# A change to a kernel

A Trainium2 kernel in Tile for eight cores. Each change is traced through the code before it is run; then its result is given, and at the end why.

## The inputs

From the reference program:

~~~python
kernel_name = 'mk_adaln_d2_jaxref_r8_f9ac0c'
~~~

The reference program's inputs, by name, type and shape, before any split over the cores:

~~~text
L0_attn_J: bfloat16 [4, 1024, 128]
L0_attn_W_Q: bfloat16 [128, 128]
L0_attn_W_K: bfloat16 [128, 128]
L0_attn_gamma: bfloat16 [128]
L0_attn_beta: bfloat16 [128]
L0_ffn_gate_w: bfloat16 [8, 128]
L0_ffn_gate_b: bfloat16 [8]
L0_ffn_w1: bfloat16 [8, 128, 512]
L0_ffn_b1: bfloat16 [8, 512]
L0_ffn_w2: bfloat16 [8, 512, 128]
L0_ffn_b2: bfloat16 [8, 128]
L0_c: bfloat16 [4, 128]
L0_wmod: bfloat16 [128, 768]
L1_attn_W_emb: bfloat16 [2048, 128]
L1_attn_W_anchor: bfloat16 [64, 64]
L1_attn_W_out: bfloat16 [128, 1024]
L1_attn_b_out: bfloat16 [128]
L1_ffn_w1_w: bfloat16 [512, 128]
L1_ffn_w1_s: bfloat16 [512]
L1_ffn_w2_w: bfloat16 [512, 128]
L1_ffn_w2_s: bfloat16 [512]
L1_ffn_h1_w: bfloat16 [512, 512]
L1_ffn_h1_s: bfloat16 [512]
L1_ffn_h2_w: bfloat16 [512, 512]
L1_ffn_h2_s: bfloat16 [512]
L1_ffn_w3_w: bfloat16 [128, 512]
L1_ffn_w3_s: bfloat16 [128]
L1_c: bfloat16 [4, 128]
L1_wmod: bfloat16 [128, 768]
~~~

## The kernel

This version passes the check below. Parts that the changes do not touch are left out, as marked.

~~~python
import math
from contextlib import ExitStack
import concourse.bass as bass
import concourse.tile as tile
from concourse import mybir
from concourse.libnrt import PhysicalAddress, get_dma_mask_from_physical, logical_to_physical_core_id
from concourse.masks import make_identity
F32 = mybir.dt.float32
BF16 = mybir.dt.bfloat16
ALU = mybir.AluOpType
ACTF = mybir.ActivationFunctionType
AX = mybir.AxisListType
EPS = 1e-5
GROUP = [list(range(8))]
DEL = 0.125
CST = 1.0 / (128.0 * DEL)
def input_shard_spec():
    ab = ("core_a", "core_b")
    return {
        "L0_attn_J": (ab, "hbm", None),
        "L0_c": (ab, None),
        "L1_c": (ab, None),
    }
def kernel(tc: tile.TileContext, ins: dict, outs: list) -> None:
    nc = tc.nc
    with ExitStack() as es:
        es.enter_context(nc.allow_low_precision("bf16 activations"))
        es.enter_context(nc.allow_non_contiguous_dma("small loads"))
        cp = es.enter_context(tc.tile_pool(name="const", bufs=1))
        wp = es.enter_context(tc.tile_pool(name="work", bufs=1))
        sp = es.enter_context(tc.tile_pool(name="small", bufs=2))
        rp = es.enter_context(tc.tile_pool(name="rot", bufs=3))
        ps = es.enter_context(tc.tile_pool(name="psum", bufs=1, space=bass.MemoryType.PSUM))
        V, A, G, P = nc.vector, nc.scalar, nc.gpsimd, nc.tensor
        def py():
            return ps.tile([128, 512], F32, name="py", bufs=8)
        def pyb():
            return ps.tile([128, 1024], BF16, name="py", bufs=8)
        def sc_(a, b):
            return slice(a * b, a * b + b)
        J = ins["L0_attn_J"]
        crow = cp.tile([1, 2, 128], BF16, name="crow")
        wmod = [cp.tile([128, 768], BF16, name=f"wmod{l}") for l in range(2)]
        A.dma_start(out=crow[:, 0, :], in_=ins["L0_c"][:, :])
        A.dma_start(out=wmod[0][:], in_=ins["L0_wmod"][:, :])
        S_ = nc.sync
        x0 = wp.tile([128, 4, 128], BF16, name="x0")
        S_.dma_start(out=x0[:], in_=J[0, :, :].rearrange("(p t) d -> p t d", t=4))
        wq = cp.tile([128, 128], BF16, name="wq")
        wk = cp.tile([128, 128], BF16, name="wk")
        S_.dma_start(out=wq[:], in_=ins["L0_attn_W_Q"][:, :])
        S_.dma_start(out=wk[:], in_=ins["L0_attn_W_K"][:, :])
        stageA = cp.tile([42, 128], BF16, name="stageA")
        stageB = cp.tile([18, 128], BF16, name="stageB")
        row = lambda k: ins[k][:].rearrange("(c p) -> c p", p=128)
        S_.dma_start(out=stageA[0:1, :], in_=row("L0_attn_gamma"))
        S_.dma_start(out=stageA[1:2, :], in_=row("L0_attn_beta"))
        S_.dma_start(out=crow[:, 1, :], in_=ins["L1_c"][:, :])
        S_.dma_start(out=stageA[2:10, :], in_=ins["L0_ffn_gate_w"][:, :])
        S_.dma_start(out=stageA[10:42, :], in_=ins["L0_ffn_b1"][:, :].rearrange("e (c p) -> (e c) p", p=128))
        S_.dma_start(out=wmod[1][:], in_=ins["L1_wmod"][:, :])
        wanc = cp.tile([64, 64], BF16, name="wanc")
        S_.dma_start(out=wanc[:], in_=ins["L1_attn_W_anchor"][:, :])
        gbr = cp.tile([1, 8], BF16, name="gbr")
        S_.dma_start(out=gbr[:], in_=ins["L0_ffn_gate_b"][:].rearrange("(o d) -> o d", o=1))
        wemb = cp.tile([128, 16, 128], BF16, name="wemb")
        wembr = ins["L1_attn_W_emb"][:, :].rearrange("(k p) c -> p k c", p=128)
        S_.dma_start(out=wemb[:, 0:8, :], in_=wembr[:, 0:8, :])
        wout = cp.tile([128, 1024], BF16, name="wout")
        S_.dma_start(out=wout[:], in_=ins["L1_attn_W_out"][:, :])
        S_.dma_start(out=wemb[:, 8:16, :], in_=wembr[:, 8:16, :])
        W1 = cp.tile([128, 8, 512], BF16, name="W1")
        for e in range(0, 8, 4):
            S_.dma_start(out=W1[:, e : e + 4, :], in_=ins["L0_ffn_w1"][e : e + 4, :, :].rearrange("e d h -> d e h"))
        W2 = cp.tile([128, 8, 4, 128], BF16, name="W2")
        for e in range(0, 8, 4):
            S_.dma_start(out=W2[:, e : e + 4, :, :].rearrange("p e c d -> p (e c) d"),
                         in_=ins["L0_ffn_w2"][e : e + 4, :, :].rearrange("e (c p) d -> p (e c) d", p=128))
        b2 = cp.tile([8, 128], BF16, name="b2")
        S_.dma_start(out=b2[:], in_=ins["L0_ffn_b2"][:, :])
        S_.dma_start(out=stageB[0:1, :], in_=row("L1_attn_b_out"))
        S_.dma_start(out=stageB[1:2, :], in_=row("L1_ffn_w3_s"))
        for i, k in enumerate(["w1_s", "w2_s", "h1_s", "h2_s"]):
            S_.dma_start(out=stageB[2 + 4 * i : 6 + 4 * i, :], in_=row("L1_ffn_" + k))
        fw = cp.tile([128, 2, 4, 128], BF16, name="fw")
        fh = cp.tile([128, 2, 4, 512], BF16, name="fh")
        fw3 = cp.tile([128, 512], BF16, name="fw3")
        for i, k in enumerate(["w1_w", "w2_w"]):
            S_.dma_start(out=fw[:, i, :, :], in_=ins["L1_ffn_" + k][:, :].rearrange("(c p) i -> p c i", p=128))
        for i, k in enumerate(["h1_w", "h2_w"]):
            S_.dma_start(out=fh[:, i, :, :], in_=ins["L1_ffn_" + k][:, :].rearrange("(c p) i -> p c i", p=128))
        S_.dma_start(out=fw3[:], in_=ins["L1_ffn_w3_w"][:, :])
        ones = cp.tile([128, 512], BF16, name="ones")
        V.memset(ones[:], 1.0)
        one11 = cp.tile([1, 1], BF16, name="one11")
        V.memset(one11[:], 1.0)
        warm = cp.tile([1, 1], F32, name="warm")
        A.activation(warm[:], one11[:], ACTF.Gelu)
        ident = cp.tile([128, 128], BF16, name="ident")
        make_identity(nc, ident[:])
        mhalf = cp.tile([128, 8], F32, name="mhalf")
        G.memset(mhalf[:], -0.5)
        ebase = cp.tile([128, 4], F32, name="ebase")
        G.memset(ebase[:], math.e)
        cst_c = cp.tile([128, 1], BF16, name="cst_c")
        V.memset(cst_c[:], CST)
        wab = cp.tile([128, 128], BF16, name="wab")
        G.memset(wab[:], 0.0)
        nms = [cp.tile([128, 128], BF16, name=f"nm{t}") for t in range(4)]
        for t in range(4):
            G.memset(nms[t][:], 0.0)
        iota8 = cp.tile([128, 8], F32, name="iota8")
        G.iota(iota8[:], pattern=[[1, 8]], base=0, channel_multiplier=0, allow_small_or_imprecise_dtypes=True)
        sel = cp.tile([128, 16, 64], BF16, name="sel")
        Cm = cp.tile([128, 128], BF16, name="Cm")
        V.tensor_scalar(Cm[:], ident[:], 1.0, -1.0 / 128.0, ALU.mult, ALU.add)
        def heat(ap, n):
            for _ in range(n):
                P.matmul(ap, lhsT=ones[:, 0:128], rhs=ones[:], start=True, stop=True)
        def bt(ap, n):
            return ap.unsqueeze(1).to_broadcast([128, n, 128])
        def run(*lists):
            lists = [list(l) for l in lists]
            while any(lists):
                for l in lists:
                    if l:
                        l.pop(0)()
        def mods_pe(l):
            cl = py()
            P.matmul(cl[:, 6:7], lhsT=crow[:, l, :], rhs=one11[:], start=True, stop=True)
            th = sp.tile([128, 1], F32, name="th")
            A.activation(th[:], cl[:, 6:7], ACTF.Tanh, scale=0.5)
            scf = sp.tile([128, 1], F32, name="scf")
            sc = sp.tile([128, 2], BF16, name="sc")
            ops = [lambda: V.scalar_tensor_tensor(scf[:], in0=th[:], scalar=1.0, in1=cl[:, 6:7], op0=ALU.add, op1=ALU.mult),
                   lambda: V.tensor_copy(sc[:, 0:1], scf[:]),
                   lambda: V.tensor_tensor(sc[:, 1:2], scf[:], sc[:, 0:1], ALU.subtract)]
            return cl, sc, ops
        def mods_mm(l, cl, sc):
            for j in range(6):
                for s_ in range(2):
                    P.matmul(cl[:, j : j + 1], lhsT=wmod[l][:, sc_(j, 128)], rhs=sc[:, s_ : s_ + 1],
                             start=(s_ == 0), stop=(s_ == 1))
        def mods_cols(l, cl):
            mc = cp.tile([128, 6], F32, name=f"mc{l}")
            D = cp.tile([128, 2], F32, name=f"D{l}")
            o = cp.tile([128, 1], F32, name=f"o{l}")
            m = cp.tile([128, 128], BF16, name=f"MTa{l}")
            ops = [lambda: V.tensor_scalar(mc[:], cl[:, 0:6], 0.5, None, ALU.mult),
                   lambda: V.tensor_scalar(D[:], mc[:, 1::3], 1.0, None, ALU.add),
                   lambda: V.scalar_tensor_tensor(o[:], in0=D[:, 0:1], scalar=-DEL, in1=mc[:, 0:1], op0=ALU.mult,
                                                  op1=ALU.add),
                   lambda: V.tensor_scalar(o[:], o[:], CST, None, ALU.mult),
                   lambda: V.tensor_scalar(m[:], ident[:], D[:, 0:1], o[:], ALU.mult, ALU.add)]
            return mc, D, m, ops
        def clampg(mc, l):
            src = mc[:, 2::3]
            sg = sp.tile([128, 2], F32, name="sg")
            g = cp.tile([128, 2], F32, name=f"g{l}")
            ops = [lambda: V.tensor_scalar(sg[:], src, 0.0, 2.0, ALU.is_ge, ALU.mult),
                   lambda: V.tensor_scalar(sg[:], sg[:], -1.0, None, ALU.add),
                   lambda: V.tensor_tensor(g[:], src, sg[:], ALU.mult),
                   lambda: V.scalar_tensor_tensor(g[:], in0=g[:], scalar=0.25, in1=sg[:], op0=ALU.max, op1=ALU.mult)]
            return g, ops
        class LN:
            def __init__(self, T, name, src):
                t_ = lambda n, w: sp.tile([128] + w, F32, name=n + name, bufs=1)
                self.st, self.mv, self.ve, self.rs, self.nb = (t_("st_", [T, 6]), t_("mv_", [T, 2]), t_("ve_", [T]),
                                                               t_("rs_", [T]), t_("nb_", [T]))
                self.src = src
            def stats(self, a, b):
                bn = lambda t: lambda: V.bn_stats(self.st[:, t, :], self.src(t))
                ag = lambda t: lambda: V.bn_aggr(self.mv[:, t, :], self.st[:, t, :])
                def fin():
                    V.tensor_scalar(self.ve[:, a:b], self.mv[:, a:b, 1], EPS, None, ALU.add)
                    G.tensor_tensor(self.rs[:, a:b], self.ve[:, a:b], mhalf[:, 0 : b - a], ALU.pow)
                return [bn(t) for t in range(a, b)] + [ag(t) for t in range(a, b)] + [fin]
            def shift(self, a, b):
                return [lambda: V.scalar_tensor_tensor(self.nb[:, a:b], in0=self.mv[:, a:b, 0], scalar=-1.0,
                                                       in1=self.rs[:, a:b], op0=ALU.mult, op1=ALU.mult),
                        lambda: V.tensor_scalar(self.nb[:, a:b], self.nb[:, a:b], DEL, None, ALU.add)]
            def shifted(self, out, t):
                V.tensor_scalar(out, self.src(t), self.rs[:, t : t + 1], self.nb[:, t : t + 1], ALU.mult, ALU.add)
            def plain(self, out, t):
                V.tensor_scalar(out, self.src(t), self.mv[:, t, 0:1], self.rs[:, t : t + 1], ALU.subtract, ALU.mult)
        ET = mybir.EngineType
        order = ExitStack()
        order.enter_context(tc.manual_schedule(engines={ET.PE, ET.Activation, ET.DVE, ET.Pool}))
        cl0, sc0, ops = mods_pe(0)
# ... lines 190 to 194 left out
        BT = wp.tile([128, 128], BF16, name="BT")
        A.copy(BT[:], BT_p[:, 0:128])
        mc0, D0, MTa0, ops = mods_cols(0, cl0)
        run(L0.stats(2, 4), ops)
        g0, ops2 = clampg(mc0, 0)
        h0 = wp.tile([128, 4, 128], BF16, name="h0")
        hs = lambda a, b: [lambda t=t: L0.shifted(h0[:, t, :], t) for t in range(a, b)]
        MmB = wp.tile([128, 256], BF16, name="MmB")
# ... lines 203 to 209 left out
        Z2 = wp.tile([128, 128], BF16, name="Z2")
# ... lines 211 to 213 left out
        CMT = wp.tile([128, 128], BF16, name="CMT")
        A.copy(CMT[:], CM_p[:, 0:128])
        A.copy(Mm, Mm_p[:, 0:128])
        X = wp.tile([128, 128], BF16, name="X")
# ... lines 218 to 225 left out
        Gs = [wp.tile([128, 128], BF16, name=f"Gs{i}") for i in range(2)]
        V.tensor_copy(Gs[0][:], G_p[:, 0:128])
        def pair_swap(dsts, srcs):
            with tc.collective(replica_groups=GROUP, alternate_barrier_sems=True, shared_outs=[d[:] for d in dsts],
                               sems=len(dsts)) as cc:
                for arm in tc.SwitchCoreId([ET.Pool], n=128):
                    peer = PhysicalAddress.from_phys(logical_to_physical_core_id(arm.logical ^ 1, arm.node_id_4),
                                                     node_id=arm.node_id_4)
                    for q, (d, s_) in enumerate(zip(dsts, srcs)):
                        cc.remote_dma(d[:], s_[:], remote_sem=cc.sems[q], pid=peer.pnc, routing_id=peer.rid,
                                      dma_engine_mask=0xFFFF)
                for q, d in enumerate(dsts):
                    cc.wait_inc(cc.sems[q], 16, acquire=[d[:]])
        pair_swap(Gs[1:], Gs[:1])
        h0T = wp.tile([128, 512], BF16, name="h0T")
        A.copy(h0T[:], hT_p[:, 0:512])
        stT_p = pyb()
        P.transpose(stT_p[:, 0:42], stageA[:], ident[0:42, 0:42])
        cols = cp.tile([128, 42], F32, name="cols")
        A.copy(cols[:], stT_p[:, 0:42])
        gwT = cp.tile([128, 8], BF16, name="gwT")
        A.copy(gwT[:], stT_p[:, 2:10])
        HX_p = py()
        P.matmul(HX_p[:], lhsT=X[:], rhs=h0T[:], start=True, stop=True)
        gc = sp.tile([128, 2], F32, name="gc")
        dg0 = cp.tile([128, 3, 128], BF16, name="dg0")
        V.tensor_scalar(gc[:], cols[:, 0:2], g0[:, 0:1], None, ALU.mult)
        for i, s_ in enumerate((gc[:, 0:1], gc[:, 1:2], g0[:, 1:2])):
            V.tensor_scalar(dg0[:, i, :], ident[:], s_, None, ALU.mult)
        M2_p = py()
        P.matmul(M2_p[:, 0:128], lhsT=CMT[:], rhs=dg0[:, 0, :], start=True, stop=True)
        HXT = wp.tile([128, 512], BF16, name="HXT")
        A.copy(HXT[:], HX_p[:])
        A.copy(MmB[:, 128:256], M2_p[:, 0:128])
        cl1, sc1, ops = mods_pe(1)
        run(ops)
        mods_mm(1, cl1, sc1)
        mc1, D1, MTa1, ops = mods_cols(1, cl1)
        xf_p = py()
        P.matmul(xf_p[:], lhsT=ident[:], rhs=x0[:].rearrange("p t d -> p (t d)"), start=True, stop=False)
        P.matmul(xf_p[:], lhsT=ones[:, 0:128], rhs=bt(dg0[:, 1, :], 4), start=False, stop=True)
        xf = wp.tile([128, 512], F32, name="xf")
        A.copy(xf[:], xf_p[:])
        Jn, Jc = py(), py()
        def jpart(dst, lhs, rhs, first):
            for t in range(4):
                P.matmul(dst[:, sc_(t, 128)], lhsT=lhs[:, sc_(t, 128)], rhs=rhs, start=(first and t == 0),
                         stop=(not first and t == 3), skip_group_check=True)
        jpart(Jn, h0T, Mm, True)
        jpart(Jc, h0T, MmB[:, 128:256], True)
        GM_p = py()
        P.matmul(GM_p[:, 0:256], lhsT=Gs[0][:], rhs=MmB[:], start=True, stop=False)
        P.matmul(GM_p[:, 0:256], lhsT=Gs[1][:], rhs=MmB[:], start=False, stop=True)
        run(ops)
        g1, ops2 = clampg(mc1, 1)
        run(ops2)
        GM = wp.tile([128, 128], BF16, name="GM")
        V.tensor_copy(GM[:], GM_p[:, 0:128])
        jpart(Jn, HXT, GM[:], False)
        GMc = wp.tile([128, 128], BF16, name="GMc")
        A.copy(GMc[:], GM_p[:, 128:256])
        jpart(Jc, HXT, GMc[:], False)
        rw_p = py()
        P.matmul(rw_p[:, 0:128], lhsT=ones[:, 0:128], rhs=dg0[:, 2, :], start=True, stop=True)
        gb0h = cp.tile([128, 128], BF16, name="gb0h")
        A.copy(gb0h[:], rw_p[:, 0:128])
        dga1 = cp.tile([128, 128], BF16, name="dga1")
        Wc0 = cp.tile([128, 1024], BF16, name="Wc0")
        Wc = cp.tile([128, 1024], BF16, name="Wc")
        woT = cp.tile([128, 8, 128], BF16, name="woT")
        U0 = cp.tile([128, 16, 128], BF16, name="U0")
        U = cp.tile([128, 16, 128], BF16, name="U")
        def prep_wab():
            wa_p = pyb()
            P.transpose(wa_p[0:64, 0:64], wanc[:], ident[0:64, 0:64])
            P.transpose(wa_p[64:128, 64:128], wanc[:], ident[0:64, 0:64])
            A.mul(wab[0:64, 0:64], wa_p[0:64, 0:64], 0.125)
            A.mul(wab[64:128, 64:128], wa_p[64:128, 64:128], 0.125)
        def prep_wc0(i):
            u = py()
            for k in range(4):
                P.matmul(u[:, sc_(k, 128)], lhsT=wemb[:, i * 4 + k, :], rhs=wab[:], start=True, stop=True)
            A.copy(Wc0[:, sc_(i, 512)], u[:])
        def prep_wc(i):
            u = py()
            P.matmul(u[:], lhsT=MTa1[:], rhs=Wc0[:, sc_(i, 512)], start=True, stop=True)
            A.copy(Wc[:, sc_(i, 512)], u[:])
        def prep_wo(i):
            u = py()
            for k in range(4):
                P.matmul(u[:, sc_(k, 128)], lhsT=wout[:, sc_(i * 4 + k, 128)], rhs=dga1[:], start=True, stop=True)
            A.copy(woT[:, sc_(i, 4), :].rearrange("p k o -> p (k o)"), u[:])
        def prep_u0(i, q):
            u = py()
            for k in range(4):
                h = i * 8 + k * 2 + q
                r = sc_(q, 64)
                P.matmul(u[:, sc_(k, 128)], lhsT=wemb[r, 8 + h // 2, :], rhs=woT[r, h // 2, :], start=True, stop=True)
            A.copy(U0[:, i * 8 + q : i * 8 + q + 7 : 2, :], u[:].rearrange("p (k o) -> p k o", k=4))
        def prep_u(i):
            u = py()
            P.matmul(u[:], lhsT=MTa1[:], rhs=U0[:, sc_(i, 4), :].rearrange("p k o -> p (k o)"), start=True, stop=True)
            A.copy(U[:, sc_(i, 4), :].rearrange("p k o -> p (k o)"), u[:])
        Lb = LN(4, "b", lambda t: Jn[:, sc_(t, 128)])
        x1 = wp.tile([128, 4, 128], F32, name="x1")
        Lc = LN(4, "c", lambda t: x1[:, t, :])
        xn1 = wp.tile([128, 4, 128], BF16, name="xn1")
        h1T = wp.tile([128, 512], BF16, name="h1T")
        def resid(t):
            V.scalar_tensor_tensor(x1[:, t, :], in0=Jc[:, sc_(t, 128)], scalar=Lb.rs[:, t : t + 1], in1=xf[:, sc_(t, 128)],
                                   op0=ALU.mult, op1=ALU.add)
        prep_wab()
        dga = lambda: V.tensor_scalar(dga1[:], ident[:], g1[:, 0:1], None, ALU.mult)
        rs_ = lambda a, b: [lambda t=t: resid(t) for t in range(a, b)]
        run(Lb.stats(0, 2))
        prep_wc0(0)
        prep_wc0(1)
        run(Lb.stats(2, 4), [dga])
        prep_wo(0)
        prep_wo(1)
        run(rs_(0, 2))
        run(Lc.stats(0, 2))
        prep_u0(0, 0)
        prep_u0(0, 1)
        prep_u0(1, 0)
        prep_u0(1, 1)
        run(rs_(2, 4))
        run(Lc.stats(2, 4))
        prep_wc(0)
        prep_wc(1)
        prep_u(0)
        prep_u(1)
        tp = [pyb(), pyb()]
        for i in range(2):
            for t in (2 * i, 2 * i + 1):
                Lc.plain(xn1[:, t, :], t)
                P.transpose(tp[i][:, sc_(t % 2, 128)], xn1[:, t, :], ident[:])
        for i in range(2):
            V.tensor_scalar(h1T[:, sc_(i, 256)], tp[i][:, 0:256], D0[:, 1:2], mc0[:, 3:4], ALU.mult, ALU.add)
        prep_u(2)
        prep_u(3)
        W2s = cp.tile([128, 32, 128], BF16, name="W2s")
        def scale_w2(e):
            G.tensor_tensor(W2s[:, sc_(e, 4), :], W2[:, e, :, :], bt(gb0h[:], 4), ALU.mult)
        gss = [None] * 8
        def up(e, c):
            if c == 0:
                gss[e] = rp.tile([128, 4, 512], BF16, name="gs", bufs=4)
            u = py()
            P.matmul(u[:], lhsT=W1[:, e, sc_(c, 128)], rhs=h1T[:], start=True, stop=True)
            A.activation(gss[e][:, c, :], u[:], ACTF.Gelu, bias=cols[:, 10 + e * 4 + c : 11 + e * 4 + c])
        for c in range(4):
            up(0, c)
# ... lines 379 to 386 left out
        g = sp.tile([128, 4, 8], F32, name="g")
        V.tensor_copy(g[:], g_p[:, 0:32].rearrange("p (t e) -> p t e", t=4))
        top = sp.tile([128, 4, 8], F32, name="top")
        idx = sp.tile([128, 4, 8], mybir.dt.uint32, name="idx")
        for t in range(4):
            V.max(top[:, t, :], g[:, t, :])
        dd = sp.tile([128, 4], F32, name="dd")
        V.tensor_tensor(dd[:], top[:, :, 1], top[:, :, 0], ALU.subtract)
        ex = sp.tile([128, 4], F32, name="ex")
        G.tensor_tensor(ex[:], ebase[:], dd[:], ALU.pow)
        for e in range(2, 8):
            scale_w2(e)
        G.memset(sel[:], 1.0)
        G.affine_select(out=sel[:], in_=sel[:], pattern=[[1, 16], [0, 64]], compare_op=ALU.is_equal, fill=0.0,
                        base=0, channel_multiplier=-1)
        b2s = cp.tile([8, 128], BF16, name="b2s")
        V.tensor_tensor(b2s[:], b2[:], gb0h[0:8, :], ALU.mult)
        for t in range(4):
            V.max_index(idx[:, t, :], top[:, t, :], g[:, t, :])
        idf = sp.tile([128, 4, 8], F32, name="idf")
        V.tensor_copy(idf[:], idx[:])
        w01 = sp.tile([128, 4, 2], F32, name="w01")
        V.tensor_scalar(w01[:, :, 0], ex[:], 1.0, None, ALU.add)
        V.reciprocal(w01[:, :, 0], w01[:, :, 0])
        V.tensor_tensor(w01[:, :, 1], ex[:], w01[:, :, 0], ALU.mult)
        wt = wp.tile([128, 4, 8], F32, name="wt")
        wt2 = wp.tile([128, 4, 8], F32, name="wt2")
        for w_, j in ((wt, 0), (wt2, 1)):
            V.tensor_tensor(w_[:], iota8[:].unsqueeze(1).to_broadcast([128, 4, 8]),
                            idf[:, :, j : j + 1].to_broadcast([128, 4, 8]), ALU.is_equal)
            V.tensor_tensor(w_[:], w_[:], w01[:, :, j : j + 1].to_broadcast([128, 4, 8]), ALU.mult)
        V.tensor_tensor(wt[:], wt[:], wt2[:], ALU.add)
        wtb = wp.tile([128, 4, 8], BF16, name="wtb")
        V.tensor_copy(wtb[:], wt[:])
        x2 = wp.tile([128, 4, 128], F32, name="x2")
        Ld = LN(4, "d", lambda t: x2[:, t, :])
        def down_mm(e, y, ts):
            for t in ts:
                for c in range(4):
                    P.matmul(y[:, sc_(t, 128)], lhsT=gss[e][:, c, sc_(t, 128)], rhs=W2s[:, e * 4 + c, :],
                             start=(c == 0), stop=(c == 3))
        def down_acc(e, y, ts):
            for t in ts:
                V.scalar_tensor_tensor(x2[:, t, :], in0=y[:, sc_(t, 128)], scalar=wt[:, t, e : e + 1],
                                       in1=(x1 if e == 0 else x2)[:, t, :], op0=ALU.mult, op1=ALU.add)
        dgs = cp.tile([128, 17, 128], BF16, name="dgs")
        fwT = cp.tile([128, 2, 512], BF16, name="fwT")
        fhT = cp.tile([128, 2, 4, 512], BF16, name="fhT")
        fw3T = cp.tile([128, 4, 128], BF16, name="fw3T")
        bob = cp.tile([128, 128], BF16, name="bob")
        def prep_dgs():
            p = pyb()
            P.transpose(p[:, 0:18], stageB[:], ident[0:18, 0:18])
            colB = cp.tile([128, 19], F32, name="colB")
            V.tensor_copy(colB[:, 0:18], p[:, 0:18])
            V.tensor_tensor(colB[:, 18:19], colB[:, 1:2], g1[:, 1:2], ALU.mult)
            for i in range(17):
                G.tensor_scalar(dgs[:, i, :], ident[:], colB[:, 2 + i : 3 + i], None, ALU.mult)
            G.tensor_copy(bob[:], colB[:, 0:1].to_broadcast([128, 128]))
        def prep_fw(i):
            u = py()
            for c in range(4):
                P.matmul(u[:, sc_(c, 128)], lhsT=fw[:, i, c, :], rhs=dgs[:, i * 4 + c, :], start=True, stop=True)
            A.copy(fwT[:, i, :], u[:])
        def prep_fh(l, i):
            u = py()
            for c in range(4):
                P.matmul(u[:, sc_(c, 128)], lhsT=fh[:, l, c, sc_(i, 128)], rhs=dgs[:, 8 + l * 4 + c, :], start=True,
                         stop=True)
            A.copy(fhT[:, l, i, :], u[:])
        def prep_fw3():
            u = py()
            for i in range(4):
                P.matmul(u[:, sc_(i, 128)], lhsT=fw3[:, sc_(i, 128)], rhs=dgs[:, 16, :], start=True, stop=True)
            A.copy(fw3T[:].rearrange("p a b -> p (a b)"), u[:])
        def extras(e):
            if e == 0:
                wT_p = pyb()
                for t in range(4):
                    P.transpose(wT_p[0:8, sc_(t, 128)], wtb[:, t, :], ident[:])
                V.tensor_copy(wT[:], wT_p[0:8, 0:512])
            if e == 1:
                bp = py()
                for t in range(4):
                    P.matmul(bp[:, sc_(t, 128)], lhsT=wT[:, sc_(t, 128)], rhs=b2s[:], start=True, stop=True)
                V.tensor_tensor(x2[:], x2[:], bp[:].rearrange("p (t d) -> p t d", t=4), ALU.add)
                prep_dgs()
        wT = wp.tile([8, 512], BF16, name="wT")
        LAG = 8
        for i in range(6, 28 + LAG):
            if i < 32:
                up(i // 4, i % 4)
            if i >= LAG:
# ... lines 480 to 483 left out
                if t == 3:
                    down_acc(e, y, range(4))
                    extras(e)
        A.activation(warm[:], one11[:], ACTF.Exp)
        ys = [py(), py()]
        for c in range(4):
# ... lines 490 to 492 left out
        down_acc(7, ys[0], (0, 1))
        run(Ld.stats(0, 2))
        down_acc(7, ys[1], (2, 3))
        run(Ld.stats(2, 4))
        prep_fw(0)
        prep_fw(1)
        prep_fh(0, 0)
        prep_fh(0, 1)
        heat(py()[:], 3)
        h2 = wp.tile([128, 4, 128], BF16, name="h2")
        h2T = wp.tile([128, 4, 128], BF16, name="h2T")
        attn = wp.tile([128, 4, 1024], BF16, name="attn")
        aT = wp.tile([128, 4, 8, 128], BF16, name="aT")
        def shape_h2(i):
            run(Ld.shift(2 * i, 2 * i + 2))
            p = pyb()
            for t in (2 * i, 2 * i + 1):
                Ld.shifted(h2[:, t, :], t)
                P.transpose(p[:, sc_(t % 2, 128)], h2[:, t, :], ident[:])
            A.copy(h2T[:, 2 * i : 2 * i + 2, :].rearrange("p a b -> p (a b)"), p[:, 0:256])
        Ls, Es, nmTs = [None] * 4, [None] * 4, [None] * 4
        def lg_mm(t):
            Ls[t] = [py(), py()]
            for q in range(2):
                P.matmul(Ls[t][q][:], lhsT=h2T[:, t, :], rhs=Wc[:, sc_(q, 512)], start=True, stop=True)
        def lg_max(t):
            for q in range(2):
                V.tensor_reduce(nms[t][:, sc_(q, 8)], Ls[t][q][:].rearrange("p (h a) -> p h a", a=64), AX.X, ALU.max,
                                negate=True)
        def lg_tr(t):
            p = pyb()
            P.transpose(p[:, 0:128], nms[t][:], ident[:])
            nmTs[t] = sp.tile([128, 128], BF16, name="nmT", bufs=4)
            A.copy(nmTs[t][:], p[:, 0:128])
        def lg_exp(t):
            Es[t] = sp.tile([128, 16, 64], BF16, name="E", bufs=4)
            for q in range(2):
                P.matmul(Ls[t][q][:], lhsT=nmTs[t][:], rhs=sel[:, sc_(q, 8), :].rearrange("p h a -> p (h a)"),
                         start=False, stop=True, skip_group_check=True)
                A.activation(Es[t][:, sc_(q, 8), :].rearrange("p h a -> p (h a)"), Ls[t][q][:], ACTF.Exp)
        def norm(t):
            E = Es[t]
            z1 = sp.tile([128, 16, 32], BF16, name="z1")
            V.tensor_tensor(z1[:], E[:, :, 0:32], E[:, :, 32:64], ALU.add)
            Z = sp.tile([128, 16], F32, name="Z", bufs=4)
            V.tensor_reduce(Z[:], z1[:], AX.X, ALU.add)
            R = sp.tile([128, 16], F32, name="R", bufs=4)
            V.reciprocal(R[:], Z[:])
            (V if t == 3 else G).tensor_tensor(attn[:, t, :].rearrange("p (h a) -> p h a", a=64), E[:],
                                               R[:].unsqueeze(2).to_broadcast([128, 16, 64]), ALU.mult)
        def accum(t):
            for q in range(2):
                P.matmul(TT[q][:], lhsT=h2[:, t, :], rhs=attn[:, t, sc_(q, 512)], start=(t == 0), stop=(t == 3))
        def atrans(t):
            p = pyb()
            for k in range(8):
                P.transpose(p[:, sc_(k, 128)], attn[:, t, sc_(k, 128)], ident[:])
            A.copy(aT[:, t, :, :].rearrange("p k n -> p (k n)"), p[:])
        shape_h2(0)
        lg_mm(0)
        lg_mm(1)
        shape_h2(1)
        lg_max(0)
        lg_mm(2)
        lg_tr(0)
        lg_exp(0)
        lg_max(1)
        lg_tr(1)
        lg_max(2)
        lg_tr(2)
        lg_exp(1)
        lg_mm(3)
        norm(0)
        lg_exp(2)
        lg_max(3)
        lg_tr(3)
        lg_exp(3)
        norm(1)
        norm(2)
        prep_fw3()
        TT = [py(), py()]
        accum(0)
        atrans(0)
        norm(3)
        prep_fh(0, 2)
        accum(1)
        atrans(1)
        prep_fh(0, 3)
        accum(2)
        accum(3)
        mine = [wp.tile([128, 512], BF16, name=f"mine{q}") for q in range(2)]
        theirs = [wp.tile([128, 512], BF16, name=f"theirs{q}") for q in range(2)]
        A.copy(mine[0][:], TT[0][:])
        V.tensor_copy(mine[1][:], TT[1][:])
        pair_swap(theirs, mine)
        P_p = [py(), py()]
        S_p = py()
        def anchors(s_, q, src):
            for k in range(4 * q, 4 * q + 4):
                P.matmul(S_p[:, k : k + 1], lhsT=src[:, sc_(k % 4, 128)], rhs=cst_c[:], start=(s_ == 0 and k == 0),
                         stop=(s_ == 1 and k == 7), skip_group_check=True)
            for k in range(4 * q, 4 * q + 4):
                for j in range(2):
                    P.matmul(P_p[q][64 * j : 64 * j + 64, sc_(k % 4, 128)], lhsT=src[:, sc_(2 * (k % 4) + j, 64)],
                             rhs=U[:, 2 * k + j, :], start=(s_ == 0 and k % 4 == 0), stop=(s_ == 1 and k % 4 == 3),
                             skip_group_check=True)
        atrans(2)
        anchors(0, 0, mine[0])
        anchors(0, 1, mine[1])
        atrans(3)
        anchors(1, 0, theirs[0])
        anchors(1, 1, theirs[1])
        S = wp.tile([128, 8], F32, name="S")
        V.tensor_scalar(S[:], S_p[:, 0:8], 1e-30, None, ALU.max)
        Ri = wp.tile([128, 8], F32, name="Ri")
        V.reciprocal(Ri[:], S[:])
        Pm = [wp.tile([128, 4, 128], BF16, name=f"Pm{q}") for q in range(2)]
        V.tensor_tensor(Pm[0][:], P_p[0][:].rearrange("p (k o) -> p k o", k=4),
                        Ri[:, 0:4].unsqueeze(2).to_broadcast([128, 4, 128]), ALU.mult)
        for k in range(4, 8):
            A.mul(Pm[1][:, k - 4, :], P_p[1][:, sc_(k - 4, 128)], Ri[:, k : k + 1])
        prep_fh(1, 0)
        prep_fh(1, 1)
        x3 = wp.tile([128, 4, 128], F32, name="x3")
        xn3 = wp.tile([128, 4, 128], BF16, name="xn3")
        h3T = wp.tile([128, 512], BF16, name="h3T")
# ... lines 619 to 632 left out
        f1 = wp.tile([128, 2, 4, 256], BF16, name="f1")
        f2 = wp.tile([128, 2, 4, 256], BF16, name="f2")
        f3 = wp.tile([128, 2, 4, 256], BF16, name="f3")
# ... lines 636 to 638 left out
        def ffn_norm(i):
            for t in (2 * i, 2 * i + 1):
                Le.plain(xn3[:, t, :], t)
        def ffn_tr(i):
            p = pyb()
            for t in (2 * i, 2 * i + 1):
                P.transpose(p[:, sc_(t, 128)], xn3[:, t, :], ident[:])
            V.tensor_scalar(h3T[:, sc_(i, 256)], p[:, sc_(i, 256)], D1[:, 1:2], mc1[:, 3:4], ALU.mult, ALU.add)
        def ffn_a(i):
            s_ = sp.tile([128, 1024], BF16, name="s_")
            for q in range(2):
                a_p = py()
                for c in range(2):
                    P.matmul(a_p[:, sc_(c, 256)], lhsT=fwT[:, 0, sc_(2 * q + c, 128)], rhs=h3T[:, sc_(i, 256)], start=True,
                             stop=True)
                A.activation(s_[:, sc_(q, 512)], a_p[:], ACTF.Silu)
            sgs[i] = s_
        def ffn_b(i):
            b_p = [py(), py()]
            for c in range(4):
                P.matmul(b_p[c // 2][:, sc_(c % 2, 256)], lhsT=fwT[:, 1, sc_(c, 128)], rhs=h3T[:, sc_(i, 256)], start=True,
                         stop=True)
            sgs[i] = (b_p, sgs[i])
        def ffn_gate(i):
            b_p, s_ = sgs[i]
            for q in range(2):
                V.tensor_tensor(fl(f1[:, i, 2 * q : 2 * q + 2, :]), b_p[q][:], s_[:, sc_(q, 512)], ALU.mult)
        def ffn_h(i, l, src, dst, split=False, mid=None):
            us = [py(), py()]
            if split:
# ... lines 669 to 678 left out
        x4 = wp.tile([128, 2, 256], BF16, name="x4")
        every = W1
        outv = outs[0].rearrange("b n d -> (b n d)").rearrange("(r p f) -> p r f", r=8, p=128)
        def ffn_out(i):
            o_p = py()
            for t in range(2):
                for c in range(4):
                    P.matmul(o_p[:, sc_(t, 128)], lhsT=f3[:, i, c, sc_(t, 128)], rhs=fw3T[:, c, :], start=(c == 0),
                             stop=(c == 3))
            V.tensor_tensor(x4[:, i, :], x3[:, 2 * i : 2 * i + 2, :].rearrange("p t d -> p (t d)"), o_p[:, 0:256], ALU.add)
# ... lines 689 to 703 left out
        with tc.collective(replica_groups=GROUP, alternate_barrier_sems=True, shared_outs=[every[:]], sems=2) as cc:
            for arm in tc.SwitchCoreId([ET.Pool, ET.SP], n=128):
# ... lines 706 to 711 left out
                for i in range(2):
                    if rank:
                        dst = PhysicalAddress.from_phys(phys[0], node_id=arm.node_id_4)
                        cc.remote_dma(every[:, rank, sc_(i, 256)], x4[:, i, :], remote_sem=cc.sems[i], pid=dst.pnc,
                                      routing_id=dst.rid, dma_engine_mask=masks[rank])
                    else:
                        cc.wait_inc(cc.sems[i], sum(bin(m).count("1") for m in masks[1:]),
                                    acquire=[every[:, :, sc_(i, 256)]])
                        nc.sync.dma_start(out=outv[:, 0, sc_(i, 256)], in_=x4[:, i, :])
                        nc.sync.dma_start(out=outv[:, 1:8, sc_(i, 256)], in_=every[:, 1:8, sc_(i, 256)])
        order.close()
~~~

## The check

Each version is built for the chip and then run in the instruction-level simulator with its race detector on. The run must end, and the outputs must be finite and agree with the reference within bounds. A version can fail by a data race, a semaphore race, a deadlock, NaN or inf, wrong values, a read of memory that it has not written, or a refusal by the build. The simulator fills memory that was never written with NaN and refuses most reads of bytes that still belong to an earlier tile. Tile gives a tile its slot at its first write; tiles of one tag take their slots in the order in which the code first writes them, while other ready work may be reordered; a deadlock over slots is found when the kernel is built.

## Change 1, to the kernel above

~~~diff
--- before.py
+++ after.py
@@ -68,28 +68,26 @@
         S_.dma_start(out=wemb[:, 0:8, :], in_=wembr[:, 0:8, :])
         wout = cp.tile([128, 1024], BF16, name="wout")
         S_.dma_start(out=wout[:], in_=ins["L1_attn_W_out"][:, :])
-        S_.dma_start(out=wemb[:, 8:16, :], in_=wembr[:, 8:16, :])
         W1 = cp.tile([128, 8, 512], BF16, name="W1")
-        for e in range(0, 8, 4):
-            S_.dma_start(out=W1[:, e : e + 4, :], in_=ins["L0_ffn_w1"][e : e + 4, :, :].rearrange("e d h -> d e h"))
         W2 = cp.tile([128, 8, 4, 128], BF16, name="W2")
-        for e in range(0, 8, 4):
-            S_.dma_start(out=W2[:, e : e + 4, :, :].rearrange("p e c d -> p (e c) d"),
-                         in_=ins["L0_ffn_w2"][e : e + 4, :, :].rearrange("e (c p) d -> p (e c) d", p=128))
-        b2 = cp.tile([8, 128], BF16, name="b2")
-        S_.dma_start(out=b2[:], in_=ins["L0_ffn_b2"][:, :])
-        S_.dma_start(out=stageB[0:1, :], in_=row("L1_attn_b_out"))
-        S_.dma_start(out=stageB[1:2, :], in_=row("L1_ffn_w3_s"))
-        for i, k in enumerate(["w1_s", "w2_s", "h1_s", "h2_s"]):
-            S_.dma_start(out=stageB[2 + 4 * i : 6 + 4 * i, :], in_=row("L1_ffn_" + k))
         fw = cp.tile([128, 2, 4, 128], BF16, name="fw")
         fh = cp.tile([128, 2, 4, 512], BF16, name="fh")
         fw3 = cp.tile([128, 512], BF16, name="fw3")
-        for i, k in enumerate(["w1_w", "w2_w"]):
-            S_.dma_start(out=fw[:, i, :, :], in_=ins["L1_ffn_" + k][:, :].rearrange("(c p) i -> p c i", p=128))
-        for i, k in enumerate(["h1_w", "h2_w"]):
-            S_.dma_start(out=fh[:, i, :, :], in_=ins["L1_ffn_" + k][:, :].rearrange("(c p) i -> p c i", p=128))
-        S_.dma_start(out=fw3[:], in_=ins["L1_ffn_w3_w"][:, :])
+        b2 = cp.tile([8, 128], BF16, name="b2")
+        S_.dma_start(out=b2[:], in_=ins["L0_ffn_b2"][:, :])
+        def load_bulk():
+            G.memset(wemb[0:1, 8:9, 0:2], 0.0)
+            S_.dma_start(out=wemb[:, 8:16, :], in_=wembr[:, 8:16, :])
+            for e in range(0, 8, 4):
+                S_.dma_start(out=W1[:, e : e + 4, :], in_=ins["L0_ffn_w1"][e : e + 4, :, :].rearrange("e d h -> d e h"))
+            for e in range(0, 8, 4):
+                S_.dma_start(out=W2[:, e : e + 4, :, :].rearrange("p e c d -> p (e c) d"),
+                             in_=ins["L0_ffn_w2"][e : e + 4, :, :].rearrange("e (c p) d -> p (e c) d", p=128))
+            for i, k in enumerate(["w1_w", "w2_w"]):
+                S_.dma_start(out=fw[:, i, :, :], in_=ins["L1_ffn_" + k][:, :].rearrange("(c p) i -> p c i", p=128))
+            for i, k in enumerate(["h1_w", "h2_w"]):
+                S_.dma_start(out=fh[:, i, :, :], in_=ins["L1_ffn_" + k][:, :].rearrange("(c p) i -> p c i", p=128))
+            S_.dma_start(out=fw3[:], in_=ins["L1_ffn_w3_w"][:, :])
         ones = cp.tile([128, 512], BF16, name="ones")
         V.memset(ones[:], 1.0)
         one11 = cp.tile([1, 1], BF16, name="one11")
@@ -130,6 +128,11 @@
             P.matmul(cl[:, 6:7], lhsT=crow[:, l, :], rhs=one11[:], start=True, stop=True)
             th = sp.tile([128, 1], F32, name="th")
             A.activation(th[:], cl[:, 6:7], ACTF.Tanh, scale=0.5)
+            if l == 0:
+                A.dma_start(out=stageB[0:1, :], in_=row("L1_attn_b_out"))
+                A.dma_start(out=stageB[1:2, :], in_=row("L1_ffn_w3_s"))
+                for i, k in enumerate(["w1_s", "w2_s", "h1_s", "h2_s"]):
+                    A.dma_start(out=stageB[2 + 4 * i : 6 + 4 * i, :], in_=row("L1_ffn_" + k))
             scf = sp.tile([128, 1], F32, name="scf")
             sc = sp.tile([128, 2], BF16, name="sc")
             ops = [lambda: V.scalar_tensor_tensor(scf[:], in0=th[:], scalar=1.0, in1=cl[:, 6:7], op0=ALU.add, op1=ALU.mult),
@@ -237,30 +240,39 @@
                 for q, d in enumerate(dsts):
                     cc.wait_inc(cc.sems[q], 16, acquire=[d[:]])
         pair_swap(Gs[1:], Gs[:1])
+        load_bulk()
+        G.memset(sel[:], 1.0)
+        G.affine_select(out=sel[:], in_=sel[:], pattern=[[1, 16], [0, 64]], compare_op=ALU.is_equal, fill=0.0,
+                        base=0, channel_multiplier=-1)
         h0T = wp.tile([128, 512], BF16, name="h0T")
         A.copy(h0T[:], hT_p[:, 0:512])
+        cl1, sc1, ops = mods_pe(1)
         stT_p = pyb()
         P.transpose(stT_p[:, 0:42], stageA[:], ident[0:42, 0:42])
+        stB_p = pyb()
+        P.transpose(stB_p[:, 0:18], stageB[:], ident[0:18, 0:18])
         cols = cp.tile([128, 42], F32, name="cols")
         A.copy(cols[:], stT_p[:, 0:42])
         gwT = cp.tile([128, 8], BF16, name="gwT")
         A.copy(gwT[:], stT_p[:, 2:10])
+        colB = cp.tile([128, 19], F32, name="colB")
+        A.copy(colB[:, 0:18], stB_p[:, 0:18])
         HX_p = py()
         P.matmul(HX_p[:], lhsT=X[:], rhs=h0T[:], start=True, stop=True)
         gc = sp.tile([128, 2], F32, name="gc")
         dg0 = cp.tile([128, 3, 128], BF16, name="dg0")
-        V.tensor_scalar(gc[:], cols[:, 0:2], g0[:, 0:1], None, ALU.mult)
-        for i, s_ in enumerate((gc[:, 0:1], gc[:, 1:2], g0[:, 1:2])):
-            V.tensor_scalar(dg0[:, i, :], ident[:], s_, None, ALU.mult)
+        run(ops, [lambda: V.tensor_scalar(gc[:], cols[:, 0:2], g0[:, 0:1], None, ALU.mult)]
+            + [lambda i=i, s_=s_: V.tensor_scalar(dg0[:, i, :], ident[:], s_, None, ALU.mult)
+               for i, s_ in enumerate((gc[:, 0:1], gc[:, 1:2], g0[:, 1:2]))])
+        mods_mm(1, cl1, sc1)
         M2_p = py()
         P.matmul(M2_p[:, 0:128], lhsT=CMT[:], rhs=dg0[:, 0, :], start=True, stop=True)
         HXT = wp.tile([128, 512], BF16, name="HXT")
         A.copy(HXT[:], HX_p[:])
         A.copy(MmB[:, 128:256], M2_p[:, 0:128])
-        cl1, sc1, ops = mods_pe(1)
-        run(ops)
-        mods_mm(1, cl1, sc1)
         mc1, D1, MTa1, ops = mods_cols(1, cl1)
+        g1, ops2 = clampg(mc1, 1)
+        run(ops, ops2)
         xf_p = py()
         P.matmul(xf_p[:], lhsT=ident[:], rhs=x0[:].rearrange("p t d -> p (t d)"), start=True, stop=False)
         P.matmul(xf_p[:], lhsT=ones[:, 0:128], rhs=bt(dg0[:, 1, :], 4), start=False, stop=True)
@@ -276,9 +288,6 @@
         GM_p = py()
         P.matmul(GM_p[:, 0:256], lhsT=Gs[0][:], rhs=MmB[:], start=True, stop=False)
         P.matmul(GM_p[:, 0:256], lhsT=Gs[1][:], rhs=MmB[:], start=False, stop=True)
-        run(ops)
-        g1, ops2 = clampg(mc1, 1)
-        run(ops2)
         GM = wp.tile([128, 128], BF16, name="GM")
         V.tensor_copy(GM[:], GM_p[:, 0:128])
         jpart(Jn, HXT, GM[:], False)
@@ -325,7 +334,7 @@
         def prep_u(i):
             u = py()
             P.matmul(u[:], lhsT=MTa1[:], rhs=U0[:, sc_(i, 4), :].rearrange("p k o -> p (k o)"), start=True, stop=True)
-            A.copy(U[:, sc_(i, 4), :].rearrange("p k o -> p (k o)"), u[:])
+            V.tensor_copy(U[:, sc_(i, 4), :].rearrange("p k o -> p (k o)"), u[:])
         Lb = LN(4, "b", lambda t: Jn[:, sc_(t, 128)])
         x1 = wp.tile([128, 4, 128], F32, name="x1")
         Lc = LN(4, "c", lambda t: x1[:, t, :])
@@ -334,36 +343,40 @@
         def resid(t):
             V.scalar_tensor_tensor(x1[:, t, :], in0=Jc[:, sc_(t, 128)], scalar=Lb.rs[:, t : t + 1], in1=xf[:, sc_(t, 128)],
                                    op0=ALU.mult, op1=ALU.add)
+        dgs = cp.tile([128, 17, 128], BF16, name="dgs")
+        bob = cp.tile([128, 128], BF16, name="bob")
+        dg = lambda a, b: [lambda i=i: V.tensor_scalar(dgs[:, i, :], ident[:], colB[:, 2 + i : 3 + i], None, ALU.mult)
+                           for i in range(a, b)]
+        rs_ = lambda a, b: [lambda t=t: resid(t) for t in range(a, b)]
         prep_wab()
-        dga = lambda: V.tensor_scalar(dga1[:], ident[:], g1[:, 0:1], None, ALU.mult)
-        rs_ = lambda a, b: [lambda t=t: resid(t) for t in range(a, b)]
         run(Lb.stats(0, 2))
         prep_wc0(0)
         prep_wc0(1)
-        run(Lb.stats(2, 4), [dga])
+        V.tensor_scalar(dga1[:], ident[:], g1[:, 0:1], None, ALU.mult)
+        run(Lb.stats(2, 4))
         prep_wo(0)
         prep_wo(1)
+        run([lambda: V.tensor_tensor(colB[:, 18:19], colB[:, 1:2], g1[:, 1:2], ALU.mult)] + dg(0, 3))
         run(rs_(0, 2))
         run(Lc.stats(0, 2))
         prep_u0(0, 0)
         prep_u0(0, 1)
+        run(rs_(2, 4))
+        run(Lc.stats(2, 4))
         prep_u0(1, 0)
         prep_u0(1, 1)
-        run(rs_(2, 4))
-        run(Lc.stats(2, 4))
-        prep_wc(0)
-        prep_wc(1)
-        prep_u(0)
-        prep_u(1)
+        run(dg(3, 5))
         tp = [pyb(), pyb()]
         for i in range(2):
             for t in (2 * i, 2 * i + 1):
                 Lc.plain(xn1[:, t, :], t)
                 P.transpose(tp[i][:, sc_(t % 2, 128)], xn1[:, t, :], ident[:])
+            if i == 0:
+                run(dg(5, 8))
         for i in range(2):
             V.tensor_scalar(h1T[:, sc_(i, 256)], tp[i][:, 0:256], D0[:, 1:2], mc0[:, 3:4], ALU.mult, ALU.add)
-        prep_u(2)
-        prep_u(3)
+        prep_wc(0)
+        prep_wc(1)
         W2s = cp.tile([128, 32, 128], BF16, name="W2s")
         def scale_w2(e):
             G.tensor_tensor(W2s[:, sc_(e, 4), :], W2[:, e, :, :], bt(gb0h[:], 4), ALU.mult)
@@ -396,9 +409,7 @@
         G.tensor_tensor(ex[:], ebase[:], dd[:], ALU.pow)
         for e in range(2, 8):
             scale_w2(e)
-        G.memset(sel[:], 1.0)
-        G.affine_select(out=sel[:], in_=sel[:], pattern=[[1, 16], [0, 64]], compare_op=ALU.is_equal, fill=0.0,
-                        base=0, channel_multiplier=-1)
+        G.tensor_copy(bob[:], colB[:, 0:1].to_broadcast([128, 128]))
         b2s = cp.tile([8, 128], BF16, name="b2s")
         V.tensor_tensor(b2s[:], b2[:], gb0h[0:8, :], ALU.mult)
         for t in range(4):
@@ -429,20 +440,9 @@
             for t in ts:
                 V.scalar_tensor_tensor(x2[:, t, :], in0=y[:, sc_(t, 128)], scalar=wt[:, t, e : e + 1],
                                        in1=(x1 if e == 0 else x2)[:, t, :], op0=ALU.mult, op1=ALU.add)
-        dgs = cp.tile([128, 17, 128], BF16, name="dgs")
         fwT = cp.tile([128, 2, 512], BF16, name="fwT")
         fhT = cp.tile([128, 2, 4, 512], BF16, name="fhT")
         fw3T = cp.tile([128, 4, 128], BF16, name="fw3T")
-        bob = cp.tile([128, 128], BF16, name="bob")
-        def prep_dgs():
-            p = pyb()
-            P.transpose(p[:, 0:18], stageB[:], ident[0:18, 0:18])
-            colB = cp.tile([128, 19], F32, name="colB")
-            V.tensor_copy(colB[:, 0:18], p[:, 0:18])
-            V.tensor_tensor(colB[:, 18:19], colB[:, 1:2], g1[:, 1:2], ALU.mult)
-            for i in range(17):
-                G.tensor_scalar(dgs[:, i, :], ident[:], colB[:, 2 + i : 3 + i], None, ALU.mult)
-            G.tensor_copy(bob[:], colB[:, 0:1].to_broadcast([128, 128]))
         def prep_fw(i):
             u = py()
             for c in range(4):
@@ -470,7 +470,10 @@
                 for t in range(4):
                     P.matmul(bp[:, sc_(t, 128)], lhsT=wT[:, sc_(t, 128)], rhs=b2s[:], start=True, stop=True)
                 V.tensor_tensor(x2[:], x2[:], bp[:].rearrange("p (t d) -> p t d", t=4), ALU.add)
-                prep_dgs()
+            if 2 <= e < 6:
+                prep_u(e - 2)
+            if e < 5:
+                run(dg(8 + 2 * e, min(10 + 2 * e, 17)))
         wT = wp.tile([8, 512], BF16, name="wT")
         LAG = 8
         for i in range(6, 28 + LAG):
@@ -498,10 +501,10 @@
         prep_fw(1)
         prep_fh(0, 0)
         prep_fh(0, 1)
-        heat(py()[:], 3)
+        heat(py()[:], 8)
         h2 = wp.tile([128, 4, 128], BF16, name="h2")
         h2T = wp.tile([128, 4, 128], BF16, name="h2T")
-        attn = wp.tile([128, 4, 1024], BF16, name="attn")
+        attn = [wp.tile([128, 64, 16], BF16, name=f"attn{t}") for t in range(4)]
         aT = wp.tile([128, 4, 8, 128], BF16, name="aT")
         def shape_h2(i):
             run(Ld.shift(2 * i, 2 * i + 2))
@@ -525,59 +528,60 @@
             nmTs[t] = sp.tile([128, 128], BF16, name="nmT", bufs=4)
             A.copy(nmTs[t][:], p[:, 0:128])
         def lg_exp(t):
-            Es[t] = sp.tile([128, 16, 64], BF16, name="E", bufs=4)
+            Es[t] = sp.tile([128, 64, 16], BF16, name="E", bufs=4)
             for q in range(2):
                 P.matmul(Ls[t][q][:], lhsT=nmTs[t][:], rhs=sel[:, sc_(q, 8), :].rearrange("p h a -> p (h a)"),
                          start=False, stop=True, skip_group_check=True)
-                A.activation(Es[t][:, sc_(q, 8), :].rearrange("p h a -> p (h a)"), Ls[t][q][:], ACTF.Exp)
+                A.activation(Es[t][:, :, sc_(q, 8)].rearrange("p a h -> p h a"),
+                             Ls[t][q][:].rearrange("p (h a) -> p h a", a=64), ACTF.Exp)
         def norm(t):
             E = Es[t]
-            z1 = sp.tile([128, 16, 32], BF16, name="z1")
-            V.tensor_tensor(z1[:], E[:, :, 0:32], E[:, :, 32:64], ALU.add)
+            z1 = sp.tile([128, 32, 16], BF16, name="z1")
+            V.tensor_tensor(z1[:], E[:, 0:32, :], E[:, 32:64, :], ALU.add)
             Z = sp.tile([128, 16], F32, name="Z", bufs=4)
-            V.tensor_reduce(Z[:], z1[:], AX.X, ALU.add)
-            R = sp.tile([128, 16], F32, name="R", bufs=4)
+            V.tensor_reduce(Z[:], z1[:].rearrange("p a h -> p h a"), AX.X, ALU.add)
+            R = sp.tile([128, 16], BF16, name="R", bufs=4)
             V.reciprocal(R[:], Z[:])
-            (V if t == 3 else G).tensor_tensor(attn[:, t, :].rearrange("p (h a) -> p h a", a=64), E[:],
-                                               R[:].unsqueeze(2).to_broadcast([128, 16, 64]), ALU.mult)
+            (G if t < 2 else V).tensor_tensor(attn[t][:], E[:], R[:].unsqueeze(1).to_broadcast([128, 64, 16]), ALU.mult)
+        def heads(t, a, b):
+            return attn[t][:, :, a:b].rearrange("p a h -> p h a")
         def accum(t):
             for q in range(2):
-                P.matmul(TT[q][:], lhsT=h2[:, t, :], rhs=attn[:, t, sc_(q, 512)], start=(t == 0), stop=(t == 3))
+                P.matmul(TT[q][:], lhsT=h2[:, t, :], rhs=heads(t, 8 * q, 8 * q + 8), start=(t == 0), stop=(t == 3))
         def atrans(t):
             p = pyb()
             for k in range(8):
-                P.transpose(p[:, sc_(k, 128)], attn[:, t, sc_(k, 128)], ident[:])
+                P.transpose(p[:, sc_(k, 128)], heads(t, 2 * k, 2 * k + 2), ident[:])
             A.copy(aT[:, t, :, :].rearrange("p k n -> p (k n)"), p[:])
         shape_h2(0)
+        shape_h2(1)
         lg_mm(0)
         lg_mm(1)
-        shape_h2(1)
         lg_max(0)
         lg_mm(2)
+        lg_max(1)
+        prep_fh(0, 2)
         lg_tr(0)
         lg_exp(0)
-        lg_max(1)
+        lg_max(2)
         lg_tr(1)
-        lg_max(2)
-        lg_tr(2)
         lg_exp(1)
         lg_mm(3)
+        lg_tr(2)
         norm(0)
+        lg_max(3)
         lg_exp(2)
-        lg_max(3)
         lg_tr(3)
         lg_exp(3)
         norm(1)
         norm(2)
+        prep_fh(0, 3)
         prep_fw3()
         TT = [py(), py()]
         accum(0)
         atrans(0)
         norm(3)
-        prep_fh(0, 2)
         accum(1)
-        atrans(1)
-        prep_fh(0, 3)
         accum(2)
         accum(3)
         mine = [wp.tile([128, 512], BF16, name=f"mine{q}") for q in range(2)]
@@ -596,6 +600,7 @@
                     P.matmul(P_p[q][64 * j : 64 * j + 64, sc_(k % 4, 128)], lhsT=src[:, sc_(2 * (k % 4) + j, 64)],
                              rhs=U[:, 2 * k + j, :], start=(s_ == 0 and k % 4 == 0), stop=(s_ == 1 and k % 4 == 3),
                              skip_group_check=True)
+        atrans(1)
         atrans(2)
         anchors(0, 0, mine[0])
         anchors(0, 1, mine[1])
@@ -715,8 +720,10 @@
                         cc.remote_dma(every[:, rank, sc_(i, 256)], x4[:, i, :], remote_sem=cc.sems[i], pid=dst.pnc,
                                       routing_id=dst.rid, dma_engine_mask=masks[rank])
                     else:
+                        if i == 0:
+                            for q in range(2):
+                                nc.sync.dma_start(out=outv[:, 0, sc_(q, 256)], in_=x4[:, q, :])
                         cc.wait_inc(cc.sems[i], sum(bin(m).count("1") for m in masks[1:]),
                                     acquire=[every[:, :, sc_(i, 256)]])
-                        nc.sync.dma_start(out=outv[:, 0, sc_(i, 256)], in_=x4[:, i, :])
                         nc.sync.dma_start(out=outv[:, 1:8, sc_(i, 256)], in_=every[:, 1:8, sc_(i, 256)])
         order.close()
~~~

### Trace

1. The hunks, in order.
 - Loads: the second half of `wemb`, W1, W2, `fw`, `fh` and `fw3` go into `load_bulk()`, and `b2` stays early. `load_bulk` begins with a two-element Pool memset of `wemb`.
 - `mods_pe`: for l == 0, the six `stageB` loads are issued from ACT.
 - After the first `pair_swap`: `load_bulk()`, `sel`, an earlier `mods_pe(1)`, a `stB_p` transpose, `colB`, merged `run` lists, and `clampg(mc1, 1)` moved up.
 - `prep_u` evacuates on DVE and moves to `extras(2..5)`. `dgs` is built on DVE in pieces and `bob` moves. `prep_u0` and `prep_wc` are reordered, and `prep_dgs` goes.
 - Attention: `heat` 3→8; `attn` becomes four [128,64,16] tiles; E and z1 are transposed in layout; R becomes BF16; phases are reordered; `atrans(1)` moves past the swap.
 - Output: rank 0 stores both x4 halves before its first `wait_inc`.

2. Bulk loads. Could a reader precede a load? `wemb[:, 8:16]` is first read in `prep_u0`, W1 in `up`, W2 in `scale_w2`, `fw`/`fh`/`fw3` in the prep functions; all follow the call among the printed lines. The memset writes partition 0, block 8, elements 0:2. The load covers the same bytes, so Tile orders it after the memset, and the zeros are overwritten.

3. Can SP block the swap it is waiting for? The `wemb` load waits for the Pool memset, which sits behind `pair_swap` on Pool. The swap needs Gs[0], fed by x0 through G_p, whose matmuls stand on PE behind those that read wq, wk, crow and wmod[0]; all these loads are issued earlier. SP work behind the blocked load is weights for later phases. `crow[:, 1, :]`, wmod[1] and stageA are also ahead. No cycle forms.

4. `stageB`. Rows 0 and 1, then 2+4i to 6+4i for i=0..3, end at 18: all 18 rows are written before the transpose reads `[18,128]`. ACT may issue plain HWDGE loads. `stB_p` is a BF16 transpose output of 18 columns, an even count. `colB[:, 0:18]` is written by `A.copy`, and column 18 from column 1 and `g1` before `dg(16,17)`.

5. `mods_pe(1)` order. PE runs the cl1 column, stT, stB, HX, then `mods_mm(1)`. ACT runs h0T, th, cols, gwT, colB. DVE's list runs scf, gc, sc0, dg0[0], sc1, dg0[1], dg0[2]. `gc` needs cols, which needs stT on PE, ahead of `mods_mm`. `mods_mm` needs sc1 and nothing on DVE ahead of sc1 needs `mods_mm`. Lambda defaults bind i and s_. Does start=True damage column 6? It clears bits, not data, and scf has already read it. Each column's two matmuls are adjacent, so no other group clears between them.

6. `run(ops, ops2)`. The first pop writes mc1, the second reads `mc[:, 2::3]` into sg: in order on DVE with the dependency tracked. D, o, g and m follow their producers. g1 exists before dga1 and before colB column 18.

7. `dgs` coverage: dg(0,3), (3,5), (5,8), then e=0: 8–10, e=1: 10–12, e=2: 12–14, e=3: 14–16, e=4: 16–17. All 17 are covered. `prep_fw(0)` uses 0–3 and `prep_fw(1)` 4–7, `prep_fh(0,·)` 8–11, `prep_fh(1,·)` 12–15, `prep_fw3` 16; all come after the loop. `bob` reads `colB[:, 0:1]`, written long before.

8. `prep_u(0..3)` at e=2..5 writes four blocks of four, 16 in all, before `anchors`. Its inputs U0 and MTa1 are complete. The PSUM tile is freed by a DVE copy placed after that e's `down_acc`; that copy needs only the PE matmul just issued, so a full pool merely delays. Lines 480–483 are not printed.

9. Slots of tag `py`, 8. Around Jn and Jc: Jn, Jc, GM_p, rw_p, wa_p, two wc0 tiles and wo(0) make eight; wo(1) can reuse Jn or any freed one, and Jn's last read is in `Lb.stats(2, 4)`, ahead of it. Jc may stay until `resid(3)`, which needs no later PE work. In attention: three logits pairs make six, `prep_fh(0,2)` seven, `lg_tr(0)` eight. `lg_exp(0)` frees two before `lg_tr(1)`, and `lg_exp(1)` two more before `lg_mm(3)`. Even under strict rotation, tr1 takes L0's first slot, L3 takes L0's second and L1's first, both already exhausted. No slot deadlock appears.

10. Logits accumulation. `lg_exp` adds with start=False into a bank whose 512 columns `lg_mm` wrote with start=True. No other tile shares that live bank, so the bits stay set. `lg_max(2)` precedes `lg_tr(2)`; `lg_max(3)` precedes `lg_tr(3)`.

11. New layout. The exp output view is [128,8,64] from E[:, :, 8q:8q+8], and the input is rearranged to [128,8,64]. Both halves fill E[128,64,16]. z1 adds a-halves to [128,32,16], and the reduction over the rearranged last axis gives Z[128,16]. R broadcasts over axis 1 to [128,64,16]. `heads(t,8q,8q+8)` yields (h,a), 512 columns in the former order, so TT and aT keep their meaning. A 3-D moving operand against a 2-D output is already used with `bt(dg0[:, 1, :], 4)`.

12. Is the transpose operand legal? `heads(t, 2 * k, 2 * k + 2)` is [128,2,64] with steps 1 and 16, serving as the data operand of a transpose. The partition is dim 0 and the later dims are element steps; the Trainium skill describes operands with up to four dims of step and count. It states no rule against a multi-dim stationary operand. A shape check in the builder cannot be excluded from the printed lines, so this stays open as a residual risk.

13. BF16 R. Rounding is about 2^-9 relative per token and head, comparable to the BF16 of attn itself, and `allow_low_precision` is entered. Sums over tokens average it. A failure on tolerance looks unlikely.

14. Moved `atrans(1)`, PE after the swap trigger: it reads attn[1], one tile on its own, and writes `aT[:, 1]` before any shown later use. Lines 619–632 are not printed; a leftover use of `attn` there cannot be seen. `norm(2)` on DVE writes attn[2] before `accum(2)`.

15. Output. For i=0 on rank 0 the two stores read x4[:,0] and x4[:,1]. Both are written by `ffn_out`, which has its body above the collective; its calls are in the partly omitted lines. Destinations `outv[:, 0, 0:256]` and `[256:512]` are disjoint from rows 1:8. The stores need only local DVE results, so the waits on peers' increments still complete; counts and acquire ranges are unchanged. Each `every` half is still read after its own wait.

16. Weighing. Every moved read has its writer ahead of it, no wait cycle was found, and space is essentially unchanged. The riskiest new access is the strided 3-D operand to `P.transpose`; its bytes come wholly from `tensor_tensor(attn[t][:], ...)`, and its 128 columns match the output slice. The forecast is a pass, with a build refusal of that operand as the leading alternative and tolerance next.

Verdict before the run: it passes the check (chance of passing: 75 in 100).

### Result

The version was refused by the build.

~~~text
AssertionError: matmul: the stationary operand (lhsT) lowers to [[1024, 128], [1, 2], [16, 64]], which must be a [K, M] pattern with exactly one free dimension (got 3 dims including the partition dim); slice or rearrange lhsT so its free dims merge (the compiler back end: "RHS AP can only have one free dimension")
~~~

## Trying a fix

The message refuses a stationary operand of [[1024, 128], [1, 2], [16, 64]]: partitions, two heads of step 1, then 64 anchors of step 16. In the `[128, 64, 16]` layout of `attn[t]` that is `heads(t, 2 * k, 2 * k + 2)`, the data given to `P.transpose` in `atrans`, the operand that step 12 left open. Two steps of 16 * 64 = 1024 and 1 cannot merge into one free dimension; the old `attn[:, t, sc_(k, 128)]` was contiguous. A repair has to give each transpose a single step and keep row 64 * j + a for head 2 * k + j. One head is such a pattern, so two transposes per k suffice and the new layout stays. In `accum`, `heads` is the moving operand and its `lhsT` is plain; no other printed `lhsT` or transpose source has this slip.

~~~diff
--- before.py
+++ after.py
@@ -552,5 +552,6 @@
             p = pyb()
             for k in range(8):
-                P.transpose(p[:, sc_(k, 128)], heads(t, 2 * k, 2 * k + 2), ident[:])
+                for j in range(2):
+                    P.transpose(p[64 * j : 64 * j + 64, sc_(k, 128)], attn[t][:, :, 2 * k + j], ident[:])
             A.copy(aT[:, t, :, :].rearrange("p k n -> p (k n)"), p[:])
         shape_h2(0)
~~~

Each source becomes [[1024, 128], [16, 64]], one free dimension, and its 64 by 128 result fills half of the partitions of block k. The halves are column tiles, as in `prep_wab` and `anchors`, so `aT` keeps its former content, and the slot count is unchanged. The source is strided, but the BF16 output is contiguous with even runs. The remaining risk is a second fault behind the build stop: the moving operand of `accum`, the BF16 `R`, or the left-out lines. Chance of passing: 82 in 100.

The patched version passed the check.

One sentence above misnames the steps: the two free dims have steps 1 and 16, and 1024 is the product 16 * 64 that the outer step of 1 would have to equal for them to merge. The run confirms that one head per transpose lifts the refusal, and that the multi-dim moving operand in `accum` and the BF16 `R` pass together; it singles out no other hunk, and the patched version was not run on a chip. The patch cures the fault for the check. It keeps the new layout and gives up one thing: `atrans` issues 16 transposes per tile instead of 8. Another place is `norm`, which could write `attn[t]` head-major.

## Why change 1 failed

The rule is the one in the build's message, which also quotes the compiler back end for it: a stationary operand is a [K, M] pattern with exactly one free dimension, and the data of a transpose is that operand. Two free dims with counts above 1, as here 2 and 64, merge only where the outer step equals the inner step times the inner count. Before the change, the source in `atrans` was a contiguous slice of one row, so it met the rule without any merging. The rule does not bind a moving operand.

On a chip. The build refuses this version, so no program exists and nothing reaches a chip.

The trace in hindsight. Step 12 had the right operand and asked the right question, but left it open "as a residual risk". It fell back on the operand's general step/count pairs and never worked out whether h and a merge. Every printed `lhsT` and transposed operand in the passing kernel reduces to one free dim, while its one printed matmul operand with two free dims is a moving one.

Step 11's precedent, `bt(dg0[:, 1, :], 4)`, is a moving operand, so it supports `accum`, which the patched version keeps and which passed, and not `atrans`. Step 16 then took 128 matching columns as the closing line, which speaks to size and not to pattern. Its leading alternative, a build refusal of that operand, is what happened. The tolerance risk of step 13 did not show in the run of the patched version.

To carry over. When a layout change makes a transposed or `lhsT` operand a strided, permuted view, write out its [step, count] pairs and check that the free dims merge into one; a moving operand with several free dims is no precedent for the stationary side.
